# A change to a kernel

A Trainium2 kernel in raw Bass. Each change is traced through the code before it is run; then its result is given, and at the end why.

## The inputs

The reference program's inputs, by name, type and shape:

~~~text
L0_attn_x: float32 [2, 1024, 128]
L0_attn_wq: float32 [128, 128]
L0_attn_bq: float32 [128]
L0_attn_wk: float32 [128, 128]
L0_attn_bk: float32 [128]
L0_attn_wv: float32 [128, 128]
L0_attn_bv: float32 [128]
L0_attn_wo: float32 [128, 128]
L0_attn_bo: float32 [128]
L0_ffn_w1_w: float32 [512, 128]
L0_ffn_w1_s: float32 [512]
L0_ffn_w2_w: float32 [512, 128]
L0_ffn_w2_s: float32 [512]
L0_ffn_h1_w: float32 [512, 512]
L0_ffn_h1_s: float32 [512]
L0_ffn_h2_w: float32 [512, 512]
L0_ffn_h2_s: float32 [512]
L0_ffn_w3_w: float32 [128, 512]
L0_ffn_w3_s: float32 [128]
~~~

## The kernel

This version passes the check below. Parts that the changes do not touch are left out, as marked.

~~~python
from contextlib import ExitStack
import concourse.bass as bass
from concourse import mybir
ALU = mybir.AluOpType
ACT = mybir.ActivationFunctionType
AX = mybir.AxisListType
F32 = mybir.dt.float32
F32R = mybir.dt.float32r
BF16 = mybir.dt.bfloat16
P = 128
B, L, D = 2, 1024, 128
H, DH = 16, 8
HID = 512
TOK = B * L
SCALE = 1.0 / H ** 0.5
EPS = 1e-5
C = 512
NC_ = TOK // C
HG = 4
NG = H // HG
G_ALL = B * NG
QC = L // C
ARENA = 16512
SLOT_BYTES = 16384
LATE_AT = ARENA + 6 * SLOT_BYTES + TOK * 4 + 3 * D * 4
U_ALL = G_ALL * QC
KT = L // P
PARTS = 3
HALVES = 2
ROWS = DH * HALVES * HALVES
GROUP = 64
MROWS = GROUP
TROWS = MROWS - PARTS
PAIR = HG // 2
QT = C // P
TURNS = HG * QT
LEAD = 14
RUN = 3
AHEAD = 2 * (TURNS + LEAD)
WHOLE = TURNS + LEAD - RUN
RUN_BEFORE = 2
FOLD = 3
FOLD_BANKS = (6, 1)
PER = 4
STEPS = PER * KT
ITERS = U_ALL // PER
LOAD_INC = [16 * 8, 16 * 4]
STORE_INC = 16 * HALVES
MROW_INC = 32
MT = HID // P
TILES = C // P
FIRST_BANKS, LATE_BANKS = [7, 0, 6, 1], (4, 5)
MAX_BANK = 2
JOB_BANKS = [0, 1, 6, 7]
STEPS_ALL = U_ALL * KT
SCORES = U_ALL * KT * HG
RUN_COLS = C * RUN // HG
RUNS = (2 * U_ALL * TURNS - AHEAD + RUN - 1) // RUN
TAIL = (RUN * (RUNS + RUN_BEFORE)) // HG
GROUPS_ALL = RUNS + STEPS_ALL - (TAIL - 1)
TURN_AT = {min((2 * TURNS * (w + 1) - 1 - AHEAD) // RUN + 3, RUNS): w for w in range(1, U_ALL)}
def heads(n):
    return ((1, 0, 3, 2), (1, 3, 0, 2))[n // HG >= TAIL][n % HG]
def scores_of(g):
    if g < RUNS:
        return range(RUN * (g + RUN_BEFORE), min(RUN * (g + RUN_BEFORE + 1), TAIL * HG))
    k = g - RUNS + TAIL - 1
    return range((k + 1) * HG, min((k + 2) * HG, SCORES))
def turn_halves(g):
    return range(AHEAD + RUN * g, min(AHEAD + RUN * (g + 1), 2 * U_ALL * TURNS)) if g < RUNS else range(0)
def pieces_of(g):
    if g < 0:
        return []
    if g >= RUNS:
        k = g - RUNS + TAIL - 1
        return [(k, 0, C)]
    c0, c1 = RUN_COLS * g, RUN_COLS * (g + 1) if g < RUNS - 1 else (TAIL - 1) * C
    return [(k, max(c0 - k * C, 0), min(c1 - k * C, C)) for k in range(c0 // C, (c1 - 1) // C + 1)]
def unit_from(g):
    return next((k // KT for k, c0, _ in pieces_of(g) if c0 == 0 and k % KT == 0), None)
def unit_to(g):
    return next((k // KT for k, _, c1 in pieces_of(g) if c1 == C and k % KT == KT - 1), None)
def bank_plan():
    order, last, plan = FIRST_BANKS[:-1], {}, {}
    held = FIRST_BANKS[-1]
    def place(key):
        bank = order.pop(0)
        order.append(bank)
        plan[key] = bank, last.get(bank)
        last[bank] = key
    place(("max", 0))
    for g in range(-RUN_BEFORE, GROUPS_ALL):
        if g in TURN_AT and g < RUNS:
            place(("max", TURN_AT[g]))
        for n in scores_of(g):
            if n == TAIL * HG:
                order[:0] = LATE_BANKS
                last.update({bank: ("reduced", 2 * U_ALL * TURNS) for bank in LATE_BANKS})
            place(("score", n))
        if g in TURN_AT and g >= RUNS:
            place(("max", TURN_AT[g]))
        w = unit_from(g)
        if w == 0:
            plan["pv", w] = held, None
        elif w is not None:
            place(("pv", w))
            order.remove(plan["pv", w][0])
            order.insert(0 if g >= RUNS else len(order), held)
            last[held] = ("unit", w - 1)
            held = plan["pv", w][0]
    return plan
PLAN = bank_plan()
WO_BANK, X1T_BANK, INEXACT_BANK = [2, 3, 6, 7], [2, 3, 6, 7], 2
GATE_BANKS, GELU_BANK = [(0, 2, 6), (0, 2, 4)], 4
W3_BANK, BACK_BANK = [6, 6, 0, 6, 2], [7, 7, 1, 7, 3]
SLICE = {"w1": 0, "w2": 1, "h1": 2, "h2": 2 + MT, "w3": 2 + 2 * MT}
SLICES = 3 + 2 * MT
LATE = SLICES + TOK // P * D // HID
PIECE = LATE // (ITERS - 1)
FLAGGED, FOLDS = 8, 7
W_STEPS = range(0, 2 * SLICES, 2)
W_RUNS = [RUNS - 26 + 5 * n // 2 for n in range(SLICES)]
STAGES = [(name, 2 * b + c) for b in range(B) for name in ("gate", "h1", "h2") for c in range(2)]
SLOT = dict(zip(STAGES, (0, 1, 2, 3, 0, 1, 2, 3, 0, 1, 2, 3)))
GELUS = [s for s in STAGES if s[0] != "gate"]
RING = 4
MOVES = [(0, 0, 8), (1, 0, 6), (1, 6, 7), (1, 7, 8)]
MOVED = [16 * HG * ((u1 - u0 + QC - 1) // QC) for _, u0, u1 in MOVES]
PIECES = [(0, 0, 4), (1, 0, 4), (2, 0, 4), (3, 0, 2), (3, 2, 4)]
JOBS = [("k", 0), ("k", 1), ("q", 0), ("q", 1), ("k", 2), ("k", 3), ("q", 2), ("q", 3)]
EARLY = 4
WARM, FILL = 9, 2
def gate_bank(c, m):
    return GATE_BANKS[c // QC][(c % QC * MT + m) % 3]
def head_of(t):
    return 2 * (t % 2) + t % TURNS // (2 * QT), t % TURNS // 2 % QT
def fold_bank(t):
    return MAX_BANK + (t + WHOLE) % 4
def build(nc, xT, wqT, wkT, wvT, woT, bq, bk, bv, bo, late,
          w1s, w2s, h1s, h2s, w3s, k_dram, q_dram, d_dram, den_dram, out):
    with ExitStack() as ctx:
        def sb(name, shape, dt=F32):
            return ctx.enter_context(nc.sbuf_tensor(name, shape, dt))
        def sem(name):
            return ctx.enter_context(nc.semaphore(name))
        arena = [sb(f"arena{n}", [P, PARTS * MT * TOK], BF16) for n in range(2)]
        xT_sb = sb("xT_sb", [P, TOK])
        wq_sb, wk_sb, wv_sb = (sb(f"w{n}_sb", [P, D]) for n in "qkv")
        wo_sb = wq_sb
        late_sb = sb("late_sb", [P, LATE, HID])
        w_sb = late_sb[:, 0:SLICES, :]
        xres = late_sb[:, SLICES:LATE, :].rearrange("p n (a d) -> p (n a) d", d=D)
        w_high = sb("w_high", [P, SLICES, HID])
        kd = w_high[:, 0:PAIR, :].bitcast(F32R)
        kd_part = [w_high[:, PAIR + j, :] for j in range(HALVES)]
        w_low = nc.alloc_sbuf_tensor_at("w_low", [P, SLICES, HID], F32, offset=LATE_AT)
        bq_sb, bk_sb = sb("bq_sb", [P, 1]), sb("bk_sb", [P, 1])
        bv_bc, bo_bc = (sb(n, [P, D]) for n in ("bv_bc", "bo_bc"))
        s3_sb = sb("s3_sb", [P, 1])
        s_sb = {n: sb(f"{n}_sb", [P, MT]) for n in ("w1s", "w2s", "h1s", "h2s")}
        ident, ident_bf = sb("ident", [P, P]), sb("ident_bf", [P, P], BF16)
        hid = [nc.alloc_sbuf_tensor_at(f"hid{n}", [P, HALVES, MT, C], F32, offset=at)
               for n, at in enumerate((ARENA, ARENA + SLOT_BYTES, ARENA + 2 * SLOT_BYTES, ARENA + 5 * SLOT_BYTES))]
        qx = nc.alloc_sbuf_tensor_at("qx", [P, 2, QC, PAIR, C], F32R, offset=ARENA)
        kx = nc.alloc_sbuf_tensor_at("kx", [P, 2, PAIR, L], F32R, offset=ARENA + 2 * QC * PAIR * C * 4)
        low = arena[0][:, 8 * PAIR * L:].bitcast(F32).rearrange("p (n t) -> p n t", n=2)
        attn = arena[1][:, 0:2 * U_ALL * C].bitcast(F32).rearrange("p (u c) -> p u c", c=C)
        wk_neg = attn[:, 2, 0:D]
        def over_sb(t):
            return attn[:, U_ALL - 4 + t % 4, :]
        probs_2 = arena[1][:, 2 * U_ALL * C:].bitcast(F32).rearrange("p (s h c) -> p s h c", s=2, h=HG)
        prt = sb("prt", [P, 4 * TOK], BF16)
        high = prt[:, 0:4 * TOK].bitcast(F32).rearrange("p (n t) -> p n t", n=2)
        part = {n: (high[:, a], low[:, a]) for a, n in enumerate("qk")}
        proj = late_sb[:, 0:4, :]
        den = prt[:, 0:2 * TOK].bitcast(F32)
        x1T = prt[:, 2 * TOK:4 * TOK].bitcast(F32).rearrange("p (s j t) -> p s j t", s=2, j=HALVES)
        attn_c = xT_sb
        den_c = [sb(f"den_c{n}", [P, (u1 - u0) * C * HG // P]) for n, (_, u0, u1) in enumerate(MOVES)]
        v_sb = sb("v_sb", [P, G_ALL, KT, HG * DH])
        v_pad = sb("v_pad", [P, 2, KT, HG, 32])
        gate, zT = (v_pad[:, :, :, :, :].rearrange("p s k h e -> p (s k h e)")[:, n * 2 * C:(n + 1) * 2 * C]
                    .rearrange("p (s c) -> p s c", s=2) for n in range(2))
        negmax = sb("negmax", [P, 2, 2, TURNS])
        negmin = sb("negmin", [P, 2, TURNS])
        zeros = sb("zeros", [P, TURNS])
# ... lines 187 to 191 left out
        def probs(k):
            if k >= TAIL:
                return probs_2[:, (k - TAIL) % 2]
            return hf if k % 3 == 2 else probs_2[:, k % 3]
        nonzero = hf[:, :, :].rearrange("p n c -> p (n c)").bitcast(BF16)\
            .rearrange("p (n c) -> p n c", c=HID)
        ones = sb("ones", [P, 1], BF16)
        inexact = sb("inexact", [1, 1], mybir.dt.int32)
        z = sb("z", [P, 2, TILES, D])
        any_more = sb("any_more", [1, 1])
        warmed = sb("warmed", [P, 1])
        stats, mv = sb("stats", [P, TILES, 6]), sb("mv", [P, 2, TILES, 2])
        veps, rstd, power = sb("veps", [P, 2, TILES]), sb("rstd", [P, 2, TILES]), sb("power", [P, TILES])
        ps = ctx.enter_context(nc.psum_tensor("ps", [P, 8, C], F32))
        def turned(w):
            return ps[:, PLAN["max", w][0], :].bitcast(BF16)[:, 0:P]
        in_x = [sem(f"in_x{c}") for c in range(NC_)]
        in_k, in_q, in_v = sem("in_k"), sem("in_q"), sem("in_v")
# ... lines 210 to 247 left out
        exp_done = sem("exp_done")
        pv_done = sem("pv_done")
        unit_out = sem("unit_out")
        moved = [sem(f"moved{n}") for n in range(len(MOVES))]
# ... lines 252 to 261 left out
        inexact_set = sem("inexact_set")
        chunk_normed = sem("chunk_normed")
        wo_done = sem("wo_done")
        z_ready = sem("z_ready")
        stats_ready = sem("stats_ready")
        var_ready = sem("var_ready")
        pow_step = sem("pow_step")
        rstd_ready = sem("rstd_ready")
        x1_ready = sem("x1_ready")
        x1_turned = sem("x1_turned")
        x1_split = sem("x1_split")
        tile_mm = sem("tile_mm")
        silu_done = sem("silu_done")
# ... lines 275 to 285 left out
        def half(t):
            return t.bitcast(F32R)
        def tile_before(stage, m):
            n = STAGES.index(stage)
            if n == 0:
                return []
            name, c = STAGES[n - 1]
            if name == "gate":
                return [(gate_ready, c * MT + m + 1)]
            return [(gelu_ready, GELUS.index((name, c)) * MT + m + 1)]
        block = ctx.enter_context(nc.Block())
        @block.sync
        def _(sp):
# ... lines 299 to 307 left out
            def store_k(b, j, g0, g1, done):
                rows = slice(g0 * HG * DH, g1 * HG * DH)
                sp.dma_start(k_dram[b * NG + g0:b * NG + g1, :, :, j].rearrange("g h d t -> (g h d) t"),
                             part["k"][j][rows, b * L:(b + 1) * L]).then_inc(done, 16)
            def store_q(c, i, g0, g1, done):
                b, qc = c // QC, c % QC
                rows = slice(g0 * HG * DH, g1 * HG * DH)
                sp.dma_start(q_dram[i, qc, b * NG + g0:b * NG + g1].rearrange("g h d j t -> (g h d) j t"),
                             part["q"][i][rows, c * C:(c + 1) * C].unsqueeze(1)
                             .broadcast_to([(g1 - g0) * HG * DH, HALVES, C])).then_inc(done, 16)
            def load_k(g, slot, t0, t1, done):
                for r in range(2):
                    for i in range(HALVES):
                        at = r * GROUP + i * HALVES * DH
                        src = k_dram[bass.ds(g, 1), r * PAIR:(r + 1) * PAIR].rearrange("o h d j t -> (o d j) h t")
                        sp.dma_start(kx[at:at + HALVES * DH, slot, :, t0:t1].bitcast(F32), src[:, :, t0:t1])\
                          .then_inc(done, 16)
            def load_q(g, slot, qc):
                for r in range(2):
                    for i in range(HALVES):
                        at = r * GROUP + i * HALVES * DH
                        src = q_dram[i, qc, bass.ds(g, 1), r * PAIR:(r + 1) * PAIR]\
                            .rearrange("o h d j t -> (o d j) h t")
                        sp.dma_start(qx[at:at + HALVES * DH, slot, qc].bitcast(F32), src)\
                          .then_inc(rows_in[slot][qc], 16)
            def load_max(i, w):
                slot, qc = w // QC % 2, w % QC
                sp.wait_ge(max_copied, i * PER + w + 1)
                for r in range(2):
                    sp.dma_start(qx[r * GROUP + TROWS:r * GROUP + MROWS, slot, qc].bitcast(F32)
                                 .rearrange("i h t -> i (h t)"),
                                 mT[PARTS * TURNS // 2 * r:PARTS * TURNS // 2 * (r + 1), w % 2, :])\
                      .then_inc(mrow_in[w % 2], 16)
# ... lines 341 to 392 left out
            with sp.Fori(0, ITERS - 1) as i:
# ... lines 394 to 396 left out
                for slot in range(2):
                    base, g = i * (STEPS * HG) + slot * 2 * KT * HG, i * 2 + slot + 2
                    sp.wait_ge(scores, base + KT * HG)
                    load_q(g, slot, 0)
# ... lines 401 to 408 left out
            def gather(n):
                b, u0, u1 = MOVES[n]
                sp.wait_ge(unit_out, b * 8 + u1 + 1)
                for j in range(HG):
                    row = attn[32 * j + DH:32 * j + DH + 1, b * 8 + u0:b * 8 + u1, :]
                    sp.dma_start(den_c[n][32 * j:32 * j + 32, :],
                                 row.rearrange("o u c -> o (u c)").rearrange("o (x y) -> o x y", x=32))\
                      .then_inc(den_in[n], 16)
            def spread(n):
                b, u0, u1 = MOVES[n]
                sp.wait_ge(den_ready, n + 1)
                g0, g1 = u0 // QC, (u1 + QC - 1) // QC
                t0, t1 = (0, L) if u1 - u0 >= QC else (u0 % QC * C, u0 % QC * C + C)
                dram = den_dram[b, :, g0:g1, t0:t1]
                sp.dma_start(dram, den_c[n][:, :]).then_inc(den_out, 16)
                sp.wait_ge(den_out, 16 * n + 16)
                for g in range(g0, g1):
                    sp.dma_start(den[g * HG * DH:(g + 1) * HG * DH, b * L + t0:b * L + t1],
                                 dram[:, g - g0].unsqueeze(1).broadcast_to([HG, DH, t1 - t0]))\
                      .then_inc(den_back[n], 16)
            def move(n):
                b, u0, u1 = MOVES[n]
                sp.wait_ge(unit_out, b * 8 + u1 + 1)
                for g in range(u0 // QC, (u1 + QC - 1) // QC):
                    q0, q1 = max(u0, g * QC), min(u1, g * QC + QC)
                    for j in range(HG):
                        sp.dma_start(attn_c[(g * HG + j) * DH:(g * HG + j + 1) * DH,
                                            b * L + (q0 - g * QC) * C:b * L + (q1 - g * QC) * C],
                                     attn[32 * j:32 * j + DH, b * 8 + q0:b * 8 + q1, :]
                                     .rearrange("d u c -> d (u c)")).then_inc(moved[n], 16)
# ... lines 439 to 453 left out
            out_t = out.rearrange("(t p) d -> p t d", p=P)
            def store(n, c, t0, t1):
                sp.wait_ge(out_ready, n + 1)
                at = bass.ds(c * TILES + t0, t1 - t0)
                sp.dma_start(out_t[:, at, :], xres[:, at, :]).then_inc(out_in, 16)
            for n, (c, t0, t1) in enumerate(PIECES):
                store(n, c, t0, t1)
            sp.wait_ge(out_in, 16 * len(PIECES))
        @block.scalar
        def _(act):
            act.dma_start(wk_sb[:], wkT).then_inc(in_k, 16)
            act.dma_start(wq_sb[:], wqT).then_inc(in_q, 16)
            def warm(func):
                nc.scalar.activation(warmed[:], zeros[:, 0:1], func)
            act.wait_ge(zeros_set, 1)
            nc.scalar.activation(warmed[:], zeros[:, 0:1], ACT.Exp).then_inc(unit_out, 1)
            def bias(name):
                return (bq_sb if name == "q" else bk_sb)[:, 0:1]
            def store_q_first(i):
                act.dma_start(q_dram[i, 0, 0:1].rearrange("g h d j t -> (g h d) j t"),
                              part["q"][i][0:HG * DH, 0:C].unsqueeze(1).broadcast_to([HG * DH, HALVES, C]))\
                   .then_inc(q_first, 16)
# ... lines 476 to 505 left out
            def exp(n):
                act.wait_ge(scores, n + 1)
                nc.scalar.activation(probs(n // HG)[:, heads(n), :], ps[:, PLAN["score", n][0], :], ACT.Exp,
                                     scale=SCALE).then_inc(exp_done, 1)
            attn_flat = arena[1][:, 0:2 * U_ALL * C].bitcast(F32)
            def copy_max(w):
                act.wait_ge(max_turned, w + 1)
                nc.scalar.activation(mT[:, w % 2, :], turned(w), ACT.Copy).then_inc(max_copied, 1)
            def copy_unit(w):
                act.wait_ge(pv_done, (w + 1) * KT)
                nc.scalar.activation(attn_flat[:, w * C:(w + 1) * C], ps[:, PLAN["pv", w][0], :], ACT.Copy)\
                   .then_inc(unit_out, 1)
            def copy_over(t):
                act.wait_ge(max_scores, 2 * t + 3 - (t - FOLD) % 2)
                if t >= FOLD + 4:
                    act.wait_ge(max_taken, 2 * (t - 3))
                nc.scalar.activation(over_sb(t), ps[:, FOLD_BANKS[t % 2], :], ACT.Relu).then_inc(over, 1)
# ... lines 523 to 526 left out
            for g in range(-RUN_BEFORE, GROUPS_ALL):
                if g in TURN_AT and g < RUNS:
                    copy_max(TURN_AT[g])
                if g > RUNS and unit_to(g - 1) is not None:
                    late_unit = unit_to(g - 1)
                else:
                    late_unit = None
                for n in scores_of(g):
                    exp(n)
                    if g >= RUNS and n % HG == 1:
                        if late_unit is not None:
                            copy_unit(late_unit)
                        if g in TURN_AT:
                            copy_max(TURN_AT[g])
                if g < RUNS and unit_to(g) is not None:
                    copy_unit(unit_to(g))
                if g in W_RUNS:
# ... lines 544 to 549 left out
            def silu(c, m):
                n = c * MT + m
                act.wait_ge(tile_mm, STAGES.index(("gate", c)) * MT + m + 1)
                if n >= 2:
                    act.wait_ge(gated, n - 1)
                nc.scalar.activation(gate[:, m % 2, :], ps[:, gate_bank(c, m), :], ACT.Silu,
                                     scale=s_sb["w1s"][:, m:m + 1]).then_inc(silu_done, 1)
            def round_gate(c, m):
                act.wait_ge(gated, c * MT + m + 1)
                nc.scalar.activation(half(hid[SLOT["gate", c]][:, 0, m, :]), hf[:, m % RING, :],
                                     ACT.Copy).then_inc(gate_high, 1)
            def gelu(name, c, m):
                act.wait_ge(tile_mm, STAGES.index((name, c)) * MT + m + 1)
                for done, count in tile_before((name, c), m):
                    act.wait_ge(done, count)
                bank, scale = ps[:, GELU_BANK + m % 2, :], s_sb[name + "s"][:, m:m + 1]
                nc.scalar.activation(hf[:, m % RING, :], bank, ACT.Gelu, scale=scale).then_inc(gelu_done, 1)
                nc.scalar.activation(half(hid[SLOT[name, c]][:, 0, m, :]), bank, ACT.Gelu, scale=scale)\
                  .then_inc(gelu_done, 1)
            def scale_out(n):
                c, t0, t1 = PIECES[n]
                act.wait_ge(w3_done, n + 1)
                if n >= 2:
                    act.wait_ge(w3_back, n - 1)
                nc.scalar.activation(zT[:, n % 2, 0:(t1 - t0) * P], ps[:, W3_BANK[n], 0:(t1 - t0) * P], ACT.Identity,
                                     scale=s3_sb[:, 0:1]).then_inc(w3_scaled, 1)
            def gate_chunk(c):
                for m in range(MT):
                    silu(c, m)
                    if (c, m) in ((1, MT - 1), (3, MT - 1)):
                        warm(ACT.Gelu)
                    if m % 2 == 1:
                        round_gate(c, m - 1)
            def gelu_chunk(name, c):
                for m in range(MT):
                    gelu(name, c, m)
# ... lines 586 to 605 left out
        def _(pool):
# ... lines 607 to 628 left out
            def stage_v(g, slot):
                nc.gpsimd.tensor_copy(
                    v_pad[:, slot, :, :, 0:DH],
                    v_sb[:, :, :, :].rearrange("p g k (h d) -> p (g k) h d", h=HG)[:, bass.ds(g * KT, KT), :, :]
                ).then_inc(v_staged, 1)
# ... lines 634 to 662 left out
            def left_w(n):
                pool.wait_ge(w_rounded, n + 1)
                nc.gpsimd.tensor_tensor(half(w_low[:, n, :]), w_sb[:, n, :], w_high[:, n, :],
                                        ALU.subtract).then_inc(w_left, 1)
            with pool.Fori(0, ITERS - 1) as i:
                split_max(i, 1)
                split_max(i, 2)
                pool.wait_ge(pv_done, i * STEPS + STEPS // 2)
                stage_v(i * 2 + 2, 0)
                split_max(i, 3)
                split_max(i, 4)
                pool.wait_ge(pv_done, i * STEPS + STEPS)
                stage_v(i * 2 + 3, 1)
            def rstds(n, slot, k):
                pool.wait_ge(var_ready, n + 1)
                nc.gpsimd.tensor_scalar(veps[:, slot, 0:k], mv[:, slot, 0:k, 1], EPS, None, ALU.add)\
                  .then_inc(pow_step, 1)
                pool.wait_ge(pow_step, n + 1)
                nc.gpsimd.tensor_tensor(rstd[:, slot, 0:k], veps[:, slot, 0:k], power[:, 0:k], ALU.pow)\
                  .then_inc(rstd_ready, 1)
            def left_gate(c):
                dst = hid[SLOT["gate", c]]
                for m in range(MT):
                    pool.wait_ge((gate_high, gate_high_odd)[m % 2], (c * MT + m) // 2 + 1)
                    if m % 2 == 1:
                        pool.wait_ge(gated, c * MT + m + 1)
                    nc.gpsimd.tensor_tensor(half(dst[:, 1, m, :]), hf[:, m % RING, :], dst[:, 0, m, :],
                                            ALU.subtract).then_inc(gate_ready, 1)
            for k in range(STEPS):
                if k % KT == 3 and k // KT + 1 < PER:
                    split_max(ITERS - 1, k // KT + 1)
                if k in W_STEPS:
# ... lines 695 to 700 left out
            for c in (0, 1):
                rstds(c, c % 2, TILES)
            left_gate(0)
            left_gate(1)
            rstds(2, 0, TILES)
            rstds(3, 1, TILES)
            left_gate(2)
            left_gate(3)
            rstds(NC_, 0, TILES)
            for n in range(1, len(PIECES)):
                c, t0, t1 = PIECES[n]
                rstds(n + NC_, n % 2, t1 - t0)
        @block.vector
        def _(dve):
            def split(n):
                name, c = JOBS[n]
                at = slice(c * C, (c + 1) * C)
                dve.wait_ge(split_high, n + 1)
                nc.vector.scalar_tensor_tensor(
                    out=part[name][1][:, at].bitcast(F32R), in0=ps[:, JOB_BANKS[n % 4], :],
                    scalar=(bq_sb if name == "q" else bk_sb)[:, 0:1], in1=part[name][0][:, at],
                    op0=ALU.add, op1=ALU.subtract).then_inc(split_low, 1)
            def no_rows(slot):
                for r in range(2):
                    at = slice(r * GROUP + ROWS, (r + 1) * GROUP)
                    nc.vector.memset(qx[at, slot].bitcast(F32), 0.0).then_inc(rows_set, 1)
# ... lines 727 to 736 left out
            for c in range(NC_):
                dve.wait_ge(v_proj, c + 1)
                b, k0 = c // (NC_ // B), (c % (NC_ // B)) * TILES
                nc.vector.tensor_tensor(
                    v_sb[:, b * NG:(b + 1) * NG, k0:k0 + TILES, :],
                    ps[:, MAX_BANK + c, :].rearrange("p (t g e) -> p g t e", t=TILES, g=NG),
                    bv_bc[:, :].rearrange("p (g e) -> p g e", g=NG).unsqueeze(2)
                    .broadcast_to([P, NG, TILES, HG * DH]),
                    ALU.add).then_inc(v_ready, 1)
            def turn(t):
                dve.wait_ge(max_scores, 2 * t + 2)
                bank = MAX_BANK + 2 * (t % 2)
                h, q = head_of(t)
                nc.vector.tensor_reduce(negmax[:, t // TURNS % 2, 0, h * QT + q:h * QT + q + 1],
                                        ps[:, bank:bank + 2, :], AX.XY, ALU.max, negate=True)\
                  .then_inc(max_taken, 2)
            def turn_folded(t):
                dve.wait_ge(over, t - FOLD + 1)
                h, q = head_of(t)
                nc.vector.tensor_tensor_reduce(over_sb(t), ps[:, fold_bank(t), :], over_sb(t),
                                               -1.0, 3.0e38, ALU.add, ALU.min,
                                               negmax[:, t // TURNS % 2, 0, h * QT + q:h * QT + q + 1])\
                  .then_inc(max_taken, 2)
            def turn_half(i, m):
                dve.wait_ge(max_scores, i * (2 * PER * TURNS) + m + 1)
                t = m // 2
                h, q = head_of(t % (PER * TURNS) + PER * TURNS)
                nc.vector.tensor_reduce(negmax[:, t // TURNS % 2, m % 2, h * QT + q:h * QT + q + 1],
                                        ps[:, MAX_BANK + m % 4, :], AX.X, ALU.max, negate=True)\
                  .then_inc(max_taken, 1)
            def larger(i, w):
                dve.wait_ge(max_taken, i * (2 * PER * TURNS) + (w + 1) * 2 * TURNS)
                if w > 0:
                    dve.wait_ge(max_split, i * PER + w)
                nc.vector.tensor_tensor(negmin[:, w % 2, :], negmax[:, w % 2, 0, :], negmax[:, w % 2, 1, :],
                                        ALU.min).then_inc(max_ready, 1)
# ... lines 773 to 781 left out
            def turn_halves_from(i, m0, m1):
                for m in range(m0, m1):
                    turn_half(i, m)
                    if m % (2 * TURNS) == 0:
                        larger(i, m // (2 * TURNS) - 1)
            with dve.Fori(0, ITERS - 1) as i:
                turn_halves_from(i, 2 * WHOLE, 2 * WHOLE + 2 * PER * TURNS)
            def invert(n):
                dve.wait_ge(den_in[n], 64)
                nc.vector.reciprocal(den_c[n][:], den_c[n][:]).then_inc(den_ready, 1)
            def norm(c):
                if c == 0:
                    dve.wait_ge(den_back[0], 16 * NG)
                    dve.wait_ge(moved[0], MOVED[0])
                if c == QC:
                    dve.wait_ge(den_back[1], 16 * (NG - 1))
                    dve.wait_ge(moved[1], MOVED[1])
                if c >= QC:
                    dve.wait_ge(den_back[c], 16)
                    dve.wait_ge(moved[c], MOVED[c])
                at = slice(c * C, (c + 1) * C)
                nc.vector.tensor_tensor(attn_c[:, at], attn_c[:, at], den[:, at], ALU.mult)\
                  .then_inc(chunk_normed, 1)
            def flag(n0, n1, at, done):
                dve.wait_ge(w_left, n1)
                nc.vector.tensor_scalar(nonzero[:, at:at + n1 - n0, :], w_low[:, n0:n1, :], 0.0, None,
                                        ALU.not_equal).then_inc(flagged, 1)
                dve.wait_ge(flagged, done)
            def fold(n, done):
                nc.vector.tensor_tensor(nonzero[:, 0:n, :], nonzero[:, 0:n, :], nonzero[:, n:2 * n, :],
                                        ALU.add).then_inc(flagged, 1)
                dve.wait_ge(flagged, done)
            def statistics(n, slot, psum, add):
                tiles = add.shape[1]
                zc = z[:, slot, 0:tiles]
                nc.vector.tensor_tensor(zc, psum.rearrange("p (t d) -> p t d", t=tiles), add, ALU.add)\
                  .then_inc(z_ready, 1)
                dve.wait_ge(z_ready, n + 1)
                for t in range(tiles):
                    ins = nc.vector.bn_stats(stats[:, t, :], zc[:, t, :])
                ins.then_inc(stats_ready, 1)
                dve.wait_ge(stats_ready, n + 1)
                for t in range(tiles):
                    ins = nc.vector.bn_aggr(mv[:, slot, t, :], stats[:, t, :])
                ins.then_inc(var_ready, 1)
            def normalize(n, slot, dst):
                dve.wait_ge(rstd_ready, n + 1)
                for t in range(dst.shape[1]):
                    ins = nc.vector.tensor_scalar(dst[:, t, :], z[:, slot, t, :], mv[:, slot, t, 0:1],
                                                  rstd[:, slot, t:t + 1], ALU.subtract, ALU.mult)
                return ins
            def first_stats(c):
                dve.wait_ge(wo_done, c + 1)
                if c == 0:
                    dve.wait_ge(xres_ready, 1)
                statistics(c, c % 2, ps[:, WO_BANK[c], :], xres[:, c * TILES:(c + 1) * TILES, :])
            def first_apply(c):
                if c == 0:
                    dve.wait_ge(v_staged, G_ALL)
                normalize(c, c % 2, x1[:, c * TILES:(c + 1) * TILES, :]).then_inc(x1_ready, 1)
            def split_x1(c):
                bank = ps[:, X1T_BANK[c], :]
                dve.wait_ge(x1_turned, c + 1)
                if c >= 2:
                    dve.wait_ge(tile_mm, (STAGES.index(("gate", c - 2)) + 1) * MT)
                nc.vector.tensor_copy(half(x1T[:, c % 2, 0, :]), bank).then_inc(x1_split, 1)
                dve.wait_ge(x1_split, 2 * c + 1)
                nc.vector.tensor_tensor(half(x1T[:, c % 2, 1, :]), bank, x1T[:, c % 2, 0, :], ALU.subtract)\
                  .then_inc(x1_split, 1)
            def gate_tile_out(out, c, m):
                return nc.vector.scalar_tensor_tensor(
                    out=out, in0=ps[:, gate_bank(c, m) + 1, :], scalar=s_sb["w2s"][:, m:m + 1],
                    in1=gate[:, m % 2, :], op0=ALU.mult, op1=ALU.mult)
            def gate_tile(c, m):
                n = c * MT + m
                dve.wait_ge(silu_done, n + 1)
                for done, count in tile_before(("gate", c), m):
                    dve.wait_ge(done, count)
                if m % 2 == 1:
                    gate_tile_out(half(hid[SLOT["gate", c]][:, 0, m, :]), c, m).then_inc(gate_high_odd, 1)
                gate_tile_out(hf[:, m % RING, :], c, m).then_inc(gated, 1)
            def left_gelu(name, c, m):
                n, dst = GELUS.index((name, c)) * MT + m, hid[SLOT[name, c]]
                dve.wait_ge(gelu_done, 2 * n + 2)
                nc.vector.tensor_tensor(half(dst[:, 1, m, :]), hf[:, m % RING, :], dst[:, 0, m, :],
                                        ALU.subtract).then_inc(gelu_ready, 1)
            turn_halves_from(ITERS - 1, 2 * WHOLE, 2 * WHOLE + 4 * KT)
            invert(0)
            turn_halves_from(ITERS - 1, 2 * WHOLE + 4 * KT, 2 * PER * TURNS)
            larger(ITERS - 1, PER - 1)
            dve.wait_ge(max_split, U_ALL)
            norm(0)
            norm(1)
            first_stats(0)
            first_stats(1)
            invert(1)
            first_apply(0)
            first_apply(1)
            flag(0, FLAGGED, 0, 1)
            fold(4, 2)
            split_x1(0)
            split_x1(1)
            fold(2, 3)
            fold(1, 4)
            flag(FLAGGED, SLICES, 1, 5)
            fold(2, 6)
            fold(1, 7)
            dve.wait_ge(counted, 1)
            nc.vector.tensor_reduce(any_more[:], ps[0:1, INEXACT_BANK, :], AX.X, ALU.max)\
              .then_inc(flagged, 1)
            dve.wait_ge(flagged, FOLDS + 1)
            nc.vector.tensor_scalar(inexact[:], any_more[:], 0.0, None, ALU.is_gt).then_inc(inexact_set, 1)
            invert(2)
            dve.wait_ge(in_ffn, 80)
            for m in range(MT):
                gate_tile(0, m)
            invert(3)
            gate_tile(1, 0)
            gate_tile(1, 1)
            gate_tile(1, 2)
            gate_tile(1, 3)
            norm(2)
            for m in range(MT):
                left_gelu("h1", 0, m)
                if m == 2:
                    first_stats(2)
            norm(3)
            first_apply(2)
            for m in range(MT):
                left_gelu("h1", 1, m)
                if m == 2:
                    first_stats(3)
            first_apply(3)
            for m in range(MT):
                left_gelu("h2", 0, m)
                if m == 0:
                    split_x1(2)
            for m in range(MT):
                left_gelu("h2", 1, m)
                if m == 0:
                    split_x1(3)
            def last_stats(n):
                c, t0, t1 = PIECES[n]
                dve.wait_ge(w3_back, n + 1)
                statistics(n + NC_, n % 2, ps[:, BACK_BANK[n], 0:(t1 - t0) * P],
                           x1[:, c * TILES + t0:c * TILES + t1, :])
            def last_apply(n):
                c, t0, t1 = PIECES[n]
                normalize(n + NC_, n % 2, xres[:, c * TILES + t0:c * TILES + t1, :]).then_inc(out_ready, 1)
            for c in (2, 3):
                for m in range(MT):
                    gate_tile(c, m)
            last_stats(0)
            for m in range(MT):
                left_gelu("h1", 2, m)
                if m == 2:
                    last_stats(1)
            last_apply(0)
            for stage in (("h1", 3), ("h2", 2), ("h2", 3)):
                for m in range(MT):
                    if (stage, m) == (("h1", 3), 1):
                        last_apply(1)
                    if (stage, m) == (("h2", 3), 2):
                        last_stats(2)
                    left_gelu(*stage, m)
            last_apply(2)
            last_stats(3)
            dve.wait_ge(out_ready, 3)
            last_stats(4)
            last_apply(3)
            last_apply(4)
        @block.tensor
        def _(pe):
            def busy(n, bank, cols=C):
                for _ in range(n):
                    nc.tensor.matmul(ps[:, bank, 0:cols], nonzero[:, 0, 0:P], nonzero[:, 0, 0:cols],
                                     start=True, stop=True)
            def job(n):
                name, c = JOBS[n]
                pe.wait_ge(in_x[c], 16)
                if n == EARLY:
                    pe.wait_ge(apart_low, 1)
                if n >= EARLY:
                    pe.wait_ge(split_low, n - EARLY + 1)
                nc.tensor.matmul(ps[:, JOB_BANKS[n % 4], :], (wq_sb if name == "q" else wk_sb)[:],
                                 xT_sb[:, c * C:(c + 1) * C], start=True, stop=True).then_inc(job_done, 1)
# ... lines 968 to 981 left out
            for c in range(NC_):
                pe.wait_ge(in_x[c], 16)
                for t in range(TILES):
                    ins = nc.tensor.matmul(ps[:, MAX_BANK + c, t * P:(t + 1) * P],
                                           xT_sb[:, c * C + t * P:c * C + (t + 1) * P], wv_sb[:],
                                           start=True, stop=True)
                ins.then_inc(v_proj, 1)
            for n in range(EARLY, len(JOBS)):
                job(n)
            pe.wait_ge(proj_ready, 1)
            busy(FILL, FIRST_BANKS[1])
            def turn_half(m):
# ... lines 994 to 998 left out
                elif m >= 4:
                    pe.wait_ge(max_taken, m - 3)
                if part == 1 and t % (QC * TURNS) == 0 and t >= PER * TURNS:
                    pe.wait_ge(rows_late[slot], t // (PER * TURNS) * LOAD_INC[1])
                if part == 0:
# ... lines 1004 to 1009 left out
            def rows_of(t):
                slot, qc, (h, q) = t // (QC * TURNS) % 2, t // TURNS % QC, head_of(t)
                at, h = slice(h // PAIR * GROUP, h // PAIR * GROUP + TROWS), h % PAIR
                return at, h, qx[at, slot, qc, h, q * P:(q + 1) * P]
            def fold_first(t):
                at, h, rows = rows_of(t)
                pe.wait_ge(max_taken, 2 * (t - 3) if t >= FOLD + 4 else 2 * (FOLD - (fold_bank(t) - MAX_BANK) // 2))
                if t % TURNS == 0:
                    pe.wait_ge(rows_in[0][t // TURNS % QC], LOAD_INC[t // TURNS % QC])
                nc.tensor.matmul(ps[:, fold_bank(t), :], rows, kx[at, 0, h, 0:C], start=True, stop=True)\
                  .then_inc(max_scores, 1)
            def fold_apart(t):
                at, h, rows = rows_of(t)
                if t >= FOLD + 2:
                    pe.wait_ge(over, t - 1 - FOLD)
                nc.tensor.matmul(ps[:, FOLD_BANKS[t % 2], :], rows, kd[at, h, :], start=True, stop=True)\
                  .then_inc(max_scores, 1)
            def bank_free(prior):
                if prior is None:
                    return
                kind, n = prior
                if kind == "max":
                    pe.wait_ge(max_copied, n + 1)
                elif kind == "score":
                    pe.wait_ge(exp_done, n + 1)
                elif kind == "unit":
                    pe.wait_ge(unit_out, n + 2)
                else:
                    pe.wait_ge(max_taken, n)
            def turn_max(w):
                pe.wait_ge(max_split, w + 1)
                bank_free(PLAN["max", w][1])
                nc.tensor.transpose(turned(w), mpart[:, w % 2, :], ident_bf[:])\
                  .then_inc(max_turned, 1)
            def score(n):
                w, kt, h = n // (KT * HG), n // HG % KT, heads(n)
                slot, qc = w // QC % 2, w % QC
                bank, prior = PLAN["score", n]
                bank_free(prior)
                if n % (KT * HG) == 0:
                    pe.wait_ge(mrow_in[w % 2], (w // 2 + 1) * MROW_INC)
                at = slice(h // PAIR * GROUP, h // PAIR * GROUP + MROWS)
                nc.tensor.matmul(ps[:, bank, :], kx[at, slot, h % PAIR, kt * P:(kt + 1) * P],
                                 qx[at, slot, qc, h % PAIR, :], start=True, stop=True)\
                  .then_inc(scores, 1)
            def product(k, c0, c1):
                w, kt = k // KT, k % KT
                if c0 == 0:
                    if kt == 0 and w % QC == 0:
                        pe.wait_ge(v_staged, w // QC + 1)
                    pe.wait_ge(exp_done, k * HG + HG)
                    if kt == 0:
                        bank_free(PLAN["pv", w][1])
                for n in range(HG):
                    ins = nc.tensor.matmul(ps[32 * n:32 * n + 32, PLAN["pv", w][0], c0:c1],
                                           v_pad[:, w // QC % 2, kt, n, :], probs(k)[:, n, c0:c1],
                                           start=(kt == 0 and c0 == 0), stop=(kt == KT - 1 and c1 == C),
                                           tile_position=(0, 32 * n))
                if c1 == C:
                    ins.then_inc(pv_done, 1)
            pe.wait_ge(v_ready, NC_)
            pe.wait_ge(rows_set, 2)
            pe.wait_ge(ones_set, 3)
            for t in range(FOLD):
                turn_half(2 * t)
                turn_half(2 * t + 1)
                busy(1, FIRST_BANKS[1])
                busy(1, FIRST_BANKS[1], C // 2)
            pe.wait_ge(kd_set, 2)
            pe.wait_ge(kd_in, LOAD_INC[1])
            pe.wait_ge(proj_ready, EARLY)
            for t in range(FOLD, WHOLE, 2):
                fold_first(t)
                fold_first(t + 1)
                fold_apart(t)
                fold_apart(t + 1)
                busy(1, FIRST_BANKS[1])
                busy(1, FIRST_BANKS[1], C // 2)
                if t == TURNS + 3:
                    pe.wait_ge(ident_ready, 3)
                    turn_max(0)
            pe.wait_ge(rows_set, 4)
            pe.wait_ge(ones_set, 5)
            pe.wait_ge(over, WHOLE - FOLD)
            def out_proj(c):
                pe.wait_ge(chunk_normed, c + 1)
                if c == 0:
                    pe.wait_ge(in_mid, 32)
                    pe.wait_ge(max_taken, 2 * U_ALL * TURNS)
                if c == 2:
                    pe.wait_ge(unit_out, U_ALL + 1)
                    pe.wait_ge(gated, MT + 2)
                if c == 3:
                    pe.wait_ge(gated, MT + 2)
                for t in range(TILES):
                    at = slice(c * C + t * P, c * C + (t + 1) * P)
                    ins = nc.tensor.matmul(ps[:, WO_BANK[c], t * P:(t + 1) * P], attn_c[:, at], wo_sb[:],
                                           start=True, stop=True)
                ins.then_inc(wo_done, 1)
            def turn_x1(c):
                pe.wait_ge(x1_ready, c + 1)
                for t in range(TILES):
                    ins = nc.tensor.transpose(ps[:, X1T_BANK[c], t * P:(t + 1) * P],
                                              x1[:, c * TILES + t, :], ident[:])
                ins.then_inc(x1_turned, 1)
            def count():
                pe.wait_ge(flagged, FOLDS)
                pe.wait_ge(x1_split, 1)
                nc.tensor.matmul(ps[0:1, INEXACT_BANK, :], ones[:], nonzero[:, 0, :],
                                 start=True, stop=True).then_inc(counted, 1)
            BEHIND = {STEPS - 11: (out_proj, 0), STEPS - 10: (out_proj, 1),
                      STEPS - 7: (turn_x1, 0), STEPS - 6: (turn_x1, 1), STEPS - 3: (count,)}
            for g in range(-RUN_BEFORE, GROUPS_ALL):
                if g in TURN_AT and g < RUNS:
                    turn_max(TURN_AT[g])
                halves, ns = turn_halves(g), scores_of(g)
                for x in range(max(len(halves), len(ns))):
                    if x < len(halves):
                        turn_half(halves[x])
                    if x < len(ns):
                        score(ns[x])
                if g in TURN_AT and g >= RUNS:
                    turn_max(TURN_AT[g])
                for piece in pieces_of(g):
                    product(*piece)
                k = g - RUNS + TAIL - 1 - STEPS * (ITERS - 1)
                if g >= RUNS and k in BEHIND:
                    stage, *of = BEHIND[k]
                    stage(*of)
            pe.wait_ge(inexact_set, 1)
            more_parts = pe.value_load(inexact[0:1, 0:1], min_val=0, max_val=1)
            def product_sums(dsts, ks, operands, done, each=True):
                def product(n, a, j, k, start, stop):
                    stationary, moving = operands(n, a, j, k)
                    return nc.tensor.matmul(dsts[n], half(stationary), half(moving), start=start, stop=stop)
                for k in range(ks):
                    for n in range(len(dsts)):
                        for j in range(HALVES):
                            if (k, j) != (ks - 1, HALVES - 1):
                                product(n, 0, j, k, k + j == 0, False)
                with pe.If(more_parts > 0):
                    for k in range(ks):
                        for n in range(len(dsts)):
                            for j in range(HALVES):
                                product(n, 1, j, k, False, False)
                for n in range(len(dsts)):
                    ins = product(n, 0, HALVES - 1, ks - 1, False, True)
                    if each or n == len(dsts) - 1:
                        ins.then_inc(done, 1)
            def weight(a, n, cols):
                return (w_high, w_low)[a][:, n, cols]
            def gate_tile(c, m):
                n = c * MT + m
                if m == 0:
                    pe.wait_ge(x1_split, 2 * c + 2)
                nth = n % (QC * MT)
                if nth >= 3:
                    pe.wait_ge(gated, n - 2)
                if n == 2:
                    pe.wait_ge(unit_out, U_ALL + 1)
                elif nth == 2:
                    pe.wait_ge(gelu_done, 2 * 2 * QC * MT)
                cols, bank = slice(m * P, (m + 1) * P), gate_bank(c, m)
                product_sums([ps[:, bank, :], ps[:, bank + 1, :]], 1,
                             lambda n, a, j, k: (weight(a, SLICE[("w1", "w2")[n]], cols), x1T[:, c % 2, j, :]), tile_mm, each=False)
            def gelu_tile(name, c, m):
                cols, n = slice(m * P, (m + 1) * P), GELUS.index((name, c)) * MT + m
                before = ("gate" if name == "h1" else "h1", c)
                src = hid[SLOT[before]]
                if n >= 2:
                    pe.wait_ge(gelu_done, 2 * n - 2)
                if (name, c, m) == ("h1", QC, 0):
                    pe.wait_ge(gated, (QC + 1) * MT + 2)
                def operands(_, a, j, k):
                    if m == 0 and a == 0 and j == 0:
                        if name == "h1":
                            pe.wait_ge(gate_ready, c * MT + k + 1)
                        else:
                            pe.wait_ge(gelu_ready, GELUS.index(before) * MT + k + 1)
                    return weight(a, SLICE[name] + k, cols), src[:, j, k, :]
                product_sums([ps[:, GELU_BANK + m % 2, :]], MT, operands, tile_mm)
            def w3_products(*pieces):
                c = PIECES[pieces[0]][0]
                src = hid[SLOT["h2", c]]
                if 0 in pieces:
                    pe.wait_ge(x1_split, 2 * NC_)
                if 1 in pieces:
                    pe.wait_ge(w3_scaled, 1)
                if 3 in pieces:
                    pe.wait_ge(w3_scaled, 2)
                def operands(n, a, j, k):
                    _, t0, t1 = PIECES[pieces[n]]
                    tile = GELUS.index(("h2", c)) * MT + k
                    if n == 0 and a == 0 and j == 0:
                        pe.wait_ge(gelu_done, 2 * tile + 2)
                    if n == 0 and j == 1 and (a == 0 or k == MT - 1):
                        pe.wait_ge(gelu_ready, tile + 1)
                    return weight(a, SLICE["w3"], slice(k * D, (k + 1) * D)), src[:, j, k, t0 * P:t1 * P]
                product_sums([ps[:, W3_BANK[n], 0:(PIECES[n][2] - PIECES[n][1]) * P] for n in pieces], MT, operands,
                             w3_done)
            def w3_turn_back(n):
                c, t0, t1 = PIECES[n]
                pe.wait_ge(w3_scaled, n + 1)
                if n in (1, 3):
                    pe.wait_ge(z_ready, NC_ + (1 if n == 1 else 2))
                for t in range(t1 - t0):
                    at = slice(t * P, (t + 1) * P)
                    ins = nc.tensor.transpose(ps[:, BACK_BANK[n], at], zT[:, n % 2, at], ident[:])
                ins.then_inc(w3_back, 1)
            AFTER = {("h1", 0, 1): (out_proj, 2), ("h1", 1, 1): (out_proj, 3),
                     ("h1", 1, 3): (turn_x1, 2), ("h2", 0, 3): (turn_x1, 3),
                     ("gate", 2, 3): (w3_turn_back, 0), ("h1", 2, 1): (w3_turn_back, 1),
                     ("h2", 3, 1): (w3_products, 2), ("h2", 3, 2): (w3_turn_back, 2)}
            for name, c in STAGES:
                if name == "gate" and c >= 2:
                    w3_products(c - 2)
                for m in range(MT):
                    if name == "gate":
                        gate_tile(c, m)
                    else:
                        gelu_tile(name, c, m)
# ... lines 1231 to 1236 left out
def kernel(L0_attn_x, L0_attn_wq, L0_attn_bq, L0_attn_wk, L0_attn_bk, L0_attn_wv, L0_attn_bv,
# ... lines 1238 to 1242 left out
    def columns(v, n):
        return np.ascontiguousarray(np.asarray(v).reshape(n, -1).T)
    def turned(w):
        return np.ascontiguousarray(np.asarray(w).T)
    def rows(a):
        return a.reshape(-1, P, a.shape[1]).transpose(1, 0, 2).reshape(P, -1)
# ... lines 1249 to 1263 left out
    args = {n: nc.dram_tensor(f"in_{n}", a.shape, F32, kind="ExternalInput").ap() for n, a in arrays.items()}
    k_dram = nc.dram_tensor("parts_k", (G_ALL, HG, DH, HALVES, L), F32, kind="Internal").ap()
    q_dram = nc.dram_tensor("parts_q", (HALVES, QC, G_ALL, HG, DH, HALVES, C), F32, kind="Internal").ap()
    d_dram = nc.dram_tensor("parts_d", (HG, DH, HALVES, C), F32, kind="Internal").ap()
    den_dram = nc.dram_tensor("den", (B, HG, NG, L), F32, kind="Internal").ap()
    out = nc.dram_tensor("out", (TOK, D), F32, kind="ExternalOutput").ap()
# ... lines 1270 to 1273 left out
~~~

## The check

Each version is built for the chip and then run in the instruction-level simulator with its race detector on. The run must end, and the outputs must be finite and agree with the reference within bounds. A version can fail by a data race, a semaphore race, a deadlock, NaN or inf, wrong values, a read of memory that it has not written, or a refusal by the build. The simulator fills memory that was never written with NaN and refuses most reads of bytes that still belong to an earlier tile.

## Change 1, to the kernel above

~~~diff
--- before.py
+++ after.py
@@ -118,6 +118,7 @@
 LATE = SLICES + TOK // P * D // HID
 PIECE = LATE // (ITERS - 1)
 FLAGGED, FOLDS = 8, 7
+HF_STEPS = max(k for k in range(TAIL) if k % 3 == 2) + 1
 W_STEPS = range(0, 2 * SLICES, 2)
 W_RUNS = [RUNS - 26 + 5 * n // 2 for n in range(SLICES)]
 STAGES = [(name, 2 * b + c) for b in range(B) for name in ("gate", "h1", "h2") for c in range(2)]
@@ -872,25 +873,26 @@
             dve.wait_ge(max_split, U_ALL)
             norm(0)
             norm(1)
-            first_stats(0)
-            first_stats(1)
-            invert(1)
-            first_apply(0)
-            first_apply(1)
+            dve.wait_ge(pv_done, HF_STEPS)
             flag(0, FLAGGED, 0, 1)
             fold(4, 2)
-            split_x1(0)
-            split_x1(1)
             fold(2, 3)
             fold(1, 4)
             flag(FLAGGED, SLICES, 1, 5)
             fold(2, 6)
             fold(1, 7)
+            invert(1)
+            first_stats(0)
+            first_apply(0)
+            split_x1(0)
+            first_stats(1)
+            first_apply(1)
             dve.wait_ge(counted, 1)
             nc.vector.tensor_reduce(any_more[:], ps[0:1, INEXACT_BANK, :], AX.X, ALU.max)\
               .then_inc(flagged, 1)
             dve.wait_ge(flagged, FOLDS + 1)
             nc.vector.tensor_scalar(inexact[:], any_more[:], 0.0, None, ALU.is_gt).then_inc(inexact_set, 1)
+            split_x1(1)
             invert(2)
             dve.wait_ge(in_ffn, 80)
             for m in range(MT):
@@ -1091,9 +1093,10 @@
             pe.wait_ge(rows_set, 4)
             pe.wait_ge(ones_set, 5)
             pe.wait_ge(over, WHOLE - FOLD)
-            def out_proj(c):
-                pe.wait_ge(chunk_normed, c + 1)
-                if c == 0:
+            def out_proj(c, t0=0, t1=TILES):
+                if t0 == 0:
+                    pe.wait_ge(chunk_normed, c + 1)
+                if c == 0 and t0 == 0:
                     pe.wait_ge(in_mid, 32)
                     pe.wait_ge(max_taken, 2 * U_ALL * TURNS)
                 if c == 2:
@@ -1101,24 +1104,28 @@
                     pe.wait_ge(gated, MT + 2)
                 if c == 3:
                     pe.wait_ge(gated, MT + 2)
-                for t in range(TILES):
+                for t in range(t0, t1):
                     at = slice(c * C + t * P, c * C + (t + 1) * P)
                     ins = nc.tensor.matmul(ps[:, WO_BANK[c], t * P:(t + 1) * P], attn_c[:, at], wo_sb[:],
                                            start=True, stop=True)
-                ins.then_inc(wo_done, 1)
-            def turn_x1(c):
-                pe.wait_ge(x1_ready, c + 1)
-                for t in range(TILES):
+                if t1 == TILES:
+                    ins.then_inc(wo_done, 1)
+            def turn_x1(c, t0=0, t1=TILES):
+                if t0 == 0:
+                    pe.wait_ge(x1_ready, c + 1)
+                for t in range(t0, t1):
                     ins = nc.tensor.transpose(ps[:, X1T_BANK[c], t * P:(t + 1) * P],
                                               x1[:, c * TILES + t, :], ident[:])
-                ins.then_inc(x1_turned, 1)
+                if t1 == TILES:
+                    ins.then_inc(x1_turned, 1)
             def count():
                 pe.wait_ge(flagged, FOLDS)
-                pe.wait_ge(x1_split, 1)
+                pe.wait_ge(x1_split, 2)
                 nc.tensor.matmul(ps[0:1, INEXACT_BANK, :], ones[:], nonzero[:, 0, :],
                                  start=True, stop=True).then_inc(counted, 1)
-            BEHIND = {STEPS - 11: (out_proj, 0), STEPS - 10: (out_proj, 1),
-                      STEPS - 7: (turn_x1, 0), STEPS - 6: (turn_x1, 1), STEPS - 3: (count,)}
+            BEHIND = {STEPS - 14 + t: (out_proj, t // TILES, t % TILES, t % TILES + 1) for t in range(2 * TILES)}
+            BEHIND.update({STEPS - 6: (turn_x1, 0, 0, 2), STEPS - 5: (turn_x1, 0, 2, TILES), STEPS - 4: (count,),
+                           STEPS - 3: (turn_x1, 1, 0, 2), STEPS - 2: (turn_x1, 1, 2, TILES)})
             for g in range(-RUN_BEFORE, GROUPS_ALL):
                 if g in TURN_AT and g < RUNS:
                     turn_max(TURN_AT[g])
~~~

### Trace

1. The diff, in order.
   - New constant `HF_STEPS`.
   - DVE tail: `wait_ge(pv_done, HF_STEPS)` is added. The flag/fold chain on `nonzero` and `invert(1)` move ahead of `first_stats(0)`. Then come `first_apply(0)`, `split_x1(0)`, `first_stats(1)`, `first_apply(1)`. `split_x1(1)` moves behind the `inexact_set` increment.
   - PE: `out_proj` and `turn_x1` take tile ranges (banks 2, 3; `wo_done`, `x1_turned`).
   - PE: `count` waits `x1_split` 2 instead of 1 (bank 2).
   - `BEHIND` is respaced over steps STEPS-14 to STEPS-2.

2. Constants. TURNS = 16, AHEAD = 2·30 = 60, U_ALL = 16, KT = 8. RUNS = (512 − 60 + 2)//3 = 151. TAIL = 3·153//4 = 114. STEPS = 32, ITERS = 4. The largest k below 114 with k % 3 == 2 is 113, so `HF_STEPS` = 114.

3. Does the new wait guard `nonzero`? That view lies over `hf`, which is `probs(k)` for k % 3 == 2 and k < 114. The last PE read is `product(113, …)`, whose last matmul raises `pv_done` to 114. PE matmuls complete in program order, as the Trainium skill states on its TensorE page, so a count of 114 covers all earlier products as well. `exp` into `hf` for step 113 precedes that product through `exp_done`. The wait replaces the cover that `wo_done` used to give, and it is sufficient.

4. Can that wait deadlock? The first group with g ≥ RUNS has step 113, i.e. k = 113 − 96 = 17. `BEHIND` begins at k = 18, after product 114. The first `out_proj` piece there waits `chunk_normed` 1 and `max_taken` 512. DVE does `norm(0)` and `norm(1)` before waiting for `pv_done` 114, which PE reaches at k = 17 without needing DVE's later work. It closes.

5. `flag` waits for `w_left` 8, then 11. ACT's rounding is placed at `W_RUNS`, the last at g = RUNS − 26 + 25 = 150. Pool's last `W_STEPS` entry is k = 20 (lines 695 to 700 are left out). PE first depends on the chain at k = 26, where `turn_x1(0)` waits `x1_ready` 1. Even a Pool wait on its own step's `pv_done` up to k = 20 would be met before that.

6. `invert(1)` waits `den_in[1]` 64. `gather(1)` waits `unit_out` 8 + 6 + 1 = 15, that is units 0 to 13 plus the warm increment. Unit 13 ends at step 111, before k = 17. On the printed lines no cycle forms; SP's call order in 439 to 453 is left out.

7. `out_proj` pieces: k = 18..21 give c = 0, tiles 0..3; k = 22..25 give c = 1. The default call still does all four tiles for c = 2 and 3. `t0 == 0` holds for the first piece, so its waits are kept, and `t1 == TILES` gives one `wo_done` per chunk. Later pieces follow on the same queue. `turn_x1(0)` falls at k = 26 and 27, `count` at 28, `turn_x1(1)` at 29 and 30. All keys are distinct and at most 31, so each is executed.

8. Statistics order. DVE runs `first_stats(0)`, `first_apply(0)`, `split_x1(0)`, `first_stats(1)`, `first_apply(1)`. Pool runs `rstds(0)` and `rstds(1)` in turn on `var_ready` 1 and 2, so the order agrees. The shared `stats` is rewritten only after `rstd_ready` 1, which follows the aggregation of chunk 0.

9. Bank 2 and `count`. Bank 2 holds out_proj(0), then the x1 transposes of chunk 0, then the count. `turn_x1(0)` waits `x1_ready` 1, after `first_stats(0)` read the bank. Is `x1_split` 2 needed? `split_x1(0)` reads bank 2 twice, in the copy (count 1) and the subtract (count 2). The folds no longer stand after the subtract, so `flagged` alone does not order it; the raised wait does. DVE reaches that subtract without needing `counted`, so there is no cycle.

10. Bank 3. It holds out_proj(1), read by `first_stats(1)`. `turn_x1(1)` waits `x1_ready` 2, which comes after that read. DVE waits `counted` (PE k = 28), reduces bank 2 and raises `inexact_set`. `turn_x1(1)` gives `x1_turned` 2, and `split_x1(1)` then reads bank 3 twice, with in-between wait `x1_split` 3. Who writes bank 3 next?

11. After the loop PE executes `pe.wait_ge(inexact_set, 1)`, the `value_load` and the first gate tiles. `gate_bank(0, 0)` is `GATE_BANKS[0][0]` = 0, so it writes banks 0 and 1. `gate_bank(0, 1)` = 2, so `gate_tile(0, 1)` writes `ps[:, 2, :]` and `ps[:, 3, :]`, the first matmuls with `start` true.

12. Which waits stand before that write?
    - `inexact_set` 1: formerly it followed `split_x1(1)` in DVE order. Now DVE raises it before `split_x1(1)`.
    - m == 0: `pe.wait_ge(x1_split, 2 * c + 2)` with c = 0 is 2, met by `split_x1(0)` alone.
    - m == 1: n = 1, nth = 1; `nth >= 3` is false, and neither the `n == 2` nor the `nth == 2` wait applies.
    - `product_sums` has no wait inside, and the operands lambda has none.

    The first wait needing `x1_split` 4 is `gate_tile(1, 0)`. The first wait on `gated` comes at n = 3. Both are after the write.

13. So PE's write of bank 3 in `gate_tile(0, 1)` and DVE's two reads of bank 3 in `split_x1(1)` are unordered. The skill's PSUM page says that a TensorE write and a VectorE access in one bank and quadrant collide, and that the hardware does not arbitrate. The gap is real as well: PE needs only products for k = 31 and a few matmuls, while DVE's copy and subtract cover 512 columns each. If PE wins, x1T slot 1 also holds gate sums in place of the transposed x1.

14. Remaining places. `x1T` slot 1 has its reader guarded by `x1_split` 4 in `gate_tile(1, 0)`. `invert(2)` merely follows `split_x1(1)`. No new operand form is introduced.

15. Weighing. The only open fault is bank 3: `split_x1(1)` was moved past the semaphore that had ordered it before `gate_tile(0, 1)`, and no replacement wait was added. A race detector that looks for missing order should report it whatever the timing, ahead of any comparison of values. The forecast is a data race on PSUM bank 3.

Verdict before the run: it fails with a data race (chance of passing: 4 in 100).

### Result

The version failed with a data race.

~~~text
PsumBankConflict: PSUM bank conflict (core 0): PE WRITE(ps) and the earlier DVE READ(ps) both use PSUM bank 3, partitions 0-31, and nothing orders them: the earlier instruction is DVE instruction #581 and engine PE is only synchronized with DVE instructions through #579.
Prior Instruction I-2990 : DVE TensorTensor wait:S[x1_split]>=3 out=[dt.float32r@prt_set+3584:[[4096, 128], [1, 512]]] in=[dt.float32@ps_set+1536:[[4096, 128], [1, 512]], dt.float32@prt_set+3072:[[4096, 128], [1, 512]]] op=AluOpType.subtract  update:S[x1_split]++1
Current Instruction I-6630 :  PE Matmult out=[dt.float32@ps_set+1536:[[4096, 128], [1, 512]]] in=[dt.float32r@prt_set+2048:[[4096, 128], [1, 512]], dt.float32r@w_high_set+640:[[5632, 128], [1, 128]]] start_tensor_calc=True stop_tensor_calc=False tile_size=(128, 128) tile_position=(0, 0) 
~~~

## Trying a fix

Steps 12 and 13 found it: I-2990 is the subtract of `split_x1(1)`, and I-6630 is `gate_tile(0, 1)`, since `w_high_set+640` is slice 1, column 128. It writes `ps_set+1536`, bank 3. A wait for `x1_split` 4 before that tile keeps the new DVE order.

~~~diff
--- before.py
+++ after.py
@@ -1170,4 +1170,6 @@
                 if m == 0:
                     pe.wait_ge(x1_split, 2 * c + 2)
+                if n == 1:
+                    pe.wait_ge(x1_split, 4)
                 nth = n % (QC * MT)
                 if nth >= 3:
~~~

Count 4 comes with the second read of bank 3, so both reads precede the write. DVE reaches it after `x1_turned` 2, which PE raises at k = 30, and needs no gate tile, so no cycle forms. All `x1_split` increments are in DVE order. Banks 0 and 1 stay free for tile 0. The remaining risk is a second fault in left-out lines or later stages, which seems small. Chance of passing: 88 in 100.

The patched version passed the check.

The pass shows that the check found no second fault behind the conflict on bank 3; the patched version was not run on a chip. The patch cures the fault: the write now follows both reads. It gives up the overlap of `gate_tile(0, 1)`, its bank 2 matmuls included, and of the PE work queued behind it with `split_x1(1)`; of `x1_split`, `gate_tile(0, 0)` still needs just count 2. Putting `split_x1(1)` back ahead of the `inexact_set` increment would also order the pair, but takes back that part of the change.

## Why change 1 failed

The deciding rule is in the Trainium skill's PSUM page: a TensorE write and a VectorE read of one bank and quadrant need an order between them. Before the change, `pe.wait_ge(inexact_set, 1)` gave it, because `split_x1(1)` stood ahead of that increment in DVE order. The fault can occur on a chip too: an overlap raises an error, and the colliding read can return wrong data (not run).

The trace in hindsight. Steps 11 to 13 decided it: they recomputed the bank of `gate_tile(0, 1)`, listed the waits before its write, and named the pair that the message reports. In the recorded run the DVE read came before the PE write, so the overwritten values that step 13 describes were not seen. The pass of the patched version is consistent with the closures in steps 4, 6 and 9. Steps 5 and 6 touched left-out lines (Pool's `W_STEPS` body, SP's call order) and said so. Step 14's point on `x1T` slot 1 holds.

To carry over. When a PSUM read is moved past a semaphore increment on its engine, find every wait on that semaphore elsewhere and check each other engine's first later access to the same bank and quadrant for another wait that covers the read.
